# A change to a kernel

A Trainium2 kernel in Tile. Each change is traced through the code before it is run; then its result is given, and at the end why.

## The inputs

From the reference program:

~~~python
kernel_name = 'mk_macaron_d1_jaxref_r4_919c31'
_drawn_inputs = setup_inputs
def setup_inputs(seed: int=0):
    np.random.seed(seed)
    _w = jnp.asarray
    def _L0_attn_setup():
        import jax, jax.numpy as jnp
        import numpy as np
        THETA = 10000.0
        def _rope(x, cos, sin):
            xr = x.reshape(*x.shape[:-1], -1, 2)
            x0, x1 = (xr[..., 0], xr[..., 1])
            o0 = x0 * cos - x1 * sin
            o1 = x0 * sin + x1 * cos
            return jnp.stack([o0, o1], axis=-1).reshape(x.shape)
        key = jax.random.key(seed)
        ks = jax.random.split(key, 7)
        B, S, D = (4, 512, 256)
        sd = 1.0 / np.sqrt(D)
        return {'x': jax.random.normal(ks[0], (B, S, D), dtype=jnp.float32), 'wq_w': jax.random.normal(ks[1], (D, D), dtype=jnp.float32) * sd, 'wq_b': jax.random.normal(ks[2], (D,), dtype=jnp.float32) * 0.01, 'wk_w': jax.random.normal(ks[3], (D, D), dtype=jnp.float32) * sd, 'wk_b': jax.random.normal(ks[4], (D,), dtype=jnp.float32) * 0.01, 'wv_w': jax.random.normal(ks[5], (D, D), dtype=jnp.float32) * sd, 'wv_b': jax.random.normal(ks[6], (D,), dtype=jnp.float32) * 0.01}
    _L0_attn_in = _L0_attn_setup()
    def _L0_ffn_setup():
        import jax, jax.numpy as jnp
        import numpy as np
        DIM = 256
        HIDDEN = 768
        SCALE = 1.0 / 127.0
        def _dequant(w_int, dtype):
            return w_int.astype(dtype) * jnp.asarray(SCALE, dtype)
        key = jax.random.key(seed)
        k_x, k_g, k_u, k_d = jax.random.split(key, 4)
        x = jax.random.normal(k_x, (4, 512, DIM), dtype=jnp.float32)
        w_gate = jax.random.randint(k_g, (HIDDEN, DIM), -127, 128, dtype=jnp.int32)
        w_up = jax.random.randint(k_u, (HIDDEN, DIM), -127, 128, dtype=jnp.int32)
        w_down = jax.random.randint(k_d, (DIM, HIDDEN), -127, 128, dtype=jnp.int32)
        return {'x': x, 'w_gate': w_gate, 'w_up': w_up, 'w_down': w_down}
    _L0_ffn_in = _L0_ffn_setup()
    _d = {'L0_attn_x': _L0_attn_in['x'], 'L0_attn_wq_w': _L0_attn_in['wq_w'], 'L0_attn_wq_b': _L0_attn_in['wq_b'], 'L0_attn_wk_w': _L0_attn_in['wk_w'], 'L0_attn_wk_b': _L0_attn_in['wk_b'], 'L0_attn_wv_w': _L0_attn_in['wv_w'], 'L0_attn_wv_b': _L0_attn_in['wv_b'], 'L0_ffn_w_gate': _L0_ffn_in['w_gate'], 'L0_ffn_w_up': _L0_ffn_in['w_up'], 'L0_ffn_w_down': _L0_ffn_in['w_down']}
    _x0 = _d['L0_attn_x']
    _d['L0_attn_x'] = jax.random.normal(jax.random.fold_in(jax.random.key(seed), 1), (16, 512, 256), dtype=_x0.dtype)
    del _x0
    return _d
def setup_inputs(seed=0):
    import zlib
    import numpy as np
    out = dict(_drawn_inputs(seed))
    spreads = {}
    factors = {'L0_attn_wq_w': 22.76,
     'L0_attn_wq_b': 200.0,
     'L0_attn_wk_w': 22.744,
     'L0_attn_wk_b': 200.0,
     'L0_attn_wv_w': 22.726,
     'L0_attn_wv_b': 200.0}
    for name, (base, spread) in spreads.items():
        noise = np.random.default_rng([zlib.crc32(name.encode()), seed]).standard_normal(out[name].shape)
        drawn = base * np.exp(spread * noise) if base else spread * noise
        out[name] = jnp.asarray(drawn.astype(out[name].dtype))
    for name, factor in factors.items():
        out[name] = (out[name] * factor).astype(out[name].dtype)
    return out
~~~

## The kernel

This version passes the check below.

~~~python
from contextlib import ExitStack
import numpy as np
import concourse.bass as bass
import concourse.tile as tile
from concourse import mybir
from concourse.masks import make_identity
from concourse._compat import with_exitstack
F32 = mybir.dt.float32
F32R = mybir.dt.float32r
I32 = mybir.dt.int32
AF = mybir.ActivationFunctionType
ALU = mybir.AluOpType
AX = mybir.AxisListType
P = 128
Q = 32
NQ = P // Q
B, S, D = 16, 512, 256
HID = 768
NC = S // P
KD = D // P
NH = HID // P
EPS = 1e-5
WSCALE = 1.0 / 127.0
DOWN = 0.5 * WSCALE * WSCALE
QSCALE = 1.0 / 16.0
THETA = 10000.0
EXACT = 4096.0
LAG = 2
@with_exitstack
def macaron_kernel(ctx: ExitStack, tc: tile.TileContext, x, wq, wk, wv, bq, bk, bv, wg, wu, wd, cos, sin, out):
    nc = tc.nc
    const = ctx.enter_context(tc.tile_pool(name="const", bufs=1))
    inputs = ctx.enter_context(tc.tile_pool(name="inputs", bufs=2))
    stat = ctx.enter_context(tc.tile_pool(name="stat", bufs=3))
    scratch = ctx.enter_context(tc.tile_pool(name="scratch", bufs=2, space=bass.MemoryType.DRAM))
    ps_mm = ctx.enter_context(tc.tile_pool(name="ps_mm", bufs=4, space=bass.MemoryType.PSUM))
    ps_tr = ctx.enter_context(tc.tile_pool(name="ps_tr", bufs=2, space=bass.MemoryType.PSUM))
    ps_acc = ctx.enter_context(tc.tile_pool(name="ps_acc", bufs=2, space=bass.MemoryType.PSUM))
    xs = [const.tile([P, NC, D], F32, name=f"x{b}") for b in range(B)]
    wr = {
        "g": const.tile([P, KD, HID], F32R, name="wg_r"),
        "u": const.tile([P, KD, HID], F32R, name="wu_r"),
        "d": const.tile([P, NH, D], F32R, name="wd_r"),
    }
    wq_sb = const.tile([P, KD, 2, P], F32, name="wq_sb")
    wk_sb = const.tile([P, KD, 2, P], F32, name="wk_sb")
    wv_sb = const.tile([P, KD, D], F32, name="wv_sb")
    bq_sb = const.tile([P, 2], F32, name="bq_sb")
    bk_sb = const.tile([P, 2], F32, name="bk_sb")
    bv_sb = const.tile([P, D], F32, name="bv_sb")
    cos_sb = const.tile([P, S], F32, name="cos_sb")
    sin_sb = const.tile([P, S], F32, name="sin_sb")
    weights = {
        "g": wg.rearrange("(k p) h -> p k h", p=P),
        "u": wu.rearrange("(k p) h -> p k h", p=P),
        "d": wd.rearrange("(k p) d -> p k d", p=P),
    }
    def load_x(b, queue):
        queue.dma_start(out=xs[b], in_=x[b].rearrange("(p c) d -> p c d", c=NC))
    stage = ExitStack()
    staged = stage.enter_context(tc.tile_pool(name="staged", bufs=1))
    wi = {w: staged.tile(list(wr[w].shape), I32, name=f"w{w}_i") for w in "gud"}
    load_x(0, nc.sync)
    for w in "gud":
        nc.sync.dma_start(out=wi[w], in_=weights[w])
    for b in range(1, 4):
        load_x(b, nc.sync)
    ident = const.tile([P, P], F32, name="ident")
    make_identity(nc, ident)
    eps = const.tile([P, 1], F32, name="eps")
    nc.gpsimd.memset(eps, EPS)
    one = const.tile([P, 1], F32, name="one")
    nc.gpsimd.memset(one, 1.0)
    stages = [(phase, b) for phase in range(3) for b in range(B)]
    def stats(i):
        b = stages[i][1]
        mv = stat.tile([P, NC, 2], F32, name="mv")
        rstd = stat.tile([P, NC], F32, name="rstd")
        shift = stat.tile([P, NC], F32, name="shift")
        for c in range(NC):
            st = stat.tile([P, 6], F32, name="st", bufs=4)
            nc.vector.bn_stats(st, xs[b][:, c, :])
            nc.vector.bn_aggr(mv[:, c, :], st)
        if i == 0:
            nc.scalar.activation(rstd, mv[:, :, 1], AF.Sqrt, bias=eps, scale=1.0)
            nc.vector.reciprocal(rstd, rstd)
        else:
            var = stat.tile([P, NC], F32, name="var")
            nc.gpsimd.tensor_scalar(var, mv[:, :, 1], EPS, None, ALU.add)
            nc.gpsimd.tensor_scalar(rstd.bitcast(I32), var.bitcast(I32), -0.5, float(0x5F3759DF), ALU.mult, ALU.add)
            for _ in range(3):
                t = stat.tile([P, NC], F32, name="newton")
                nc.gpsimd.tensor_tensor(t, rstd, rstd, ALU.mult)
                nc.gpsimd.tensor_tensor(t, t, var, ALU.mult)
                nc.gpsimd.tensor_scalar(t, t, -0.5, 1.5, ALU.mult, ALU.add)
                nc.gpsimd.tensor_tensor(rstd, rstd, t, ALU.mult)
        nc.gpsimd.tensor_scalar(shift, mv[:, :, 0], -1.0, None, ALU.mult)
        nc.gpsimd.tensor_tensor(shift, shift, rstd, ALU.mult)
        return rstd, shift
    def normed(i, found, pool):
        b = stages[i][1]
        rstd, shift = found
        z = pool.tile([P, NC, D], F32, name="z", bufs=1)
        for c in range(NC):
            nc.scalar.activation(
                z[:, c, :], xs[b][:, c, :], AF.Identity, bias=shift[:, c : c + 1], scale=rstd[:, c : c + 1]
            )
        return z
    def by_tile(t):
        return t.rearrange("p (a c j) -> p c a j", c=NC, j=Q)
    def tiled(t):
        return t.rearrange("p (c a j) -> p c a j", a=NQ, j=Q)
    TURNED = [P, NQ, KD, NC * Q]
    z = normed(0, stats(0), staged)
    high0 = inputs.tile(TURNED, F32R, name="high0", tag="zT_h")
    low0 = inputs.tile(TURNED, F32R, name="low0", tag="zT_l")
    large = stat.tile([P, 3], F32, name="large", bufs=1)
    turns = []
    for n, w in enumerate("gud"):
        nc.vector.tensor_reduce(
            large[:, n : n + 1], wi[w], AX.XY, ALU.max, apply_absolute_value=True
        )
        nc.scalar.copy(wr[w], wi[w])
        if n < KD:
            tr = ps_tr.tile([P, S], F32, name="tr")
            for c in range(NC):
                nc.tensor.transpose(tr[:, bass.ts(c, P)], z[:, c, bass.ts(n, P)], ident)
            seen = lambda t, k=n: t[:, :, k, :].rearrange("p a (c j) -> p c a j", j=Q)
            nc.scalar.copy(seen(high0), tiled(tr))
            turns.append((tr, seen))
    over = stat.tile([P, 3], F32, name="over", bufs=1)
    nc.vector.tensor_scalar(over, large, EXACT, None, ALU.is_gt)
    count = ps_acc.tile([1, 3], F32, name="acc")
    nc.tensor.matmul(count, one, over, start=True, stop=True)
    found = stat.tile([1, 1], F32, name="found", bufs=1)
    nc.vector.tensor_reduce(found, count, AX.X, ALU.add)
    flag = stat.tile([1, 1], I32, name="flag", bufs=1)
    nc.vector.tensor_copy(flag, found)
    for tr, seen in turns:
        nc.vector.tensor_tensor(seen(low0), tiled(tr), seen(high0.bitcast(F32)), ALU.subtract)
    general = nc.values_load(flag, min_val=0, max_val=3 * P)
    stage.close()
    def layers(exact, work, att):
        for b in range(4, B):
            load_x(b, nc.gpsimd)
        nc.gpsimd.dma_start(out=wq_sb, in_=wq.rearrange("(k p) t e -> p k t e", p=P))
        nc.gpsimd.dma_start(out=wk_sb, in_=wk.rearrange("(k p) t e -> p k t e", p=P))
        nc.gpsimd.dma_start(out=wv_sb, in_=wv.rearrange("(k p) e -> p k e", p=P))
        nc.gpsimd.dma_start(out=bq_sb, in_=bq.rearrange("(i t) -> i t", t=2))
        nc.gpsimd.dma_start(out=bk_sb, in_=bk.rearrange("(i t) -> i t", t=2))
        nc.gpsimd.dma_start(out=bv_sb, in_=bv.rearrange("(o d) -> o d", o=1).to_broadcast([P, D]))
        nc.gpsimd.dma_start(out=cos_sb, in_=cos)
        nc.gpsimd.dma_start(out=sin_sb, in_=sin)
        if exact:
            wf = wr
        else:
            wf = {}
            for w in "gud":
                whole = att.tile(list(wr[w].shape), I32, name=f"w{w}_w", bufs=1)
                nc.sync.dma_start(out=whole, in_=weights[w])
                wf[w] = whole.bitcast(F32)
                nc.vector.tensor_copy(wf[w], whole)
        def planes(source, pool, shape, name, bufs, engine, seen=lambda t: t):
            if not exact:
                whole = pool.tile(shape, F32, name=f"{name}_w", tag=f"{name}_h", bufs=bufs)
                nc.scalar.copy(seen(whole), source)
                return [whole]
            high = pool.tile(shape, F32R, name=f"{name}_h", tag=f"{name}_h", bufs=bufs)
            nc.scalar.copy(seen(high), source)
            low = pool.tile(shape, F32R, name=f"{name}_l", tag=f"{name}_l", bufs=bufs)
            engine.tensor_tensor(seen(low), source, seen(high.bitcast(F32)), ALU.subtract)
            return [high, low]
        ready = {}
        def measure(i):
            if i < len(stages):
                ready[i] = stats(i)
        def norm(i):
            if i < len(stages):
                ready[i] = normed(i, ready[i], work)
        def moved(name, blocks, shape, bufs):
            spread = scratch.tile([P, NQ, shape[1] * shape[2] * shape[3] // NQ], F32, name=f"{name}_d")
            nc.sync.dma_start(out=spread, in_=blocks)
            into = work.tile(shape, F32, name=name, bufs=bufs)
            for q in range(NQ):
                nc.sync.dma_start(
                    out=into[q * Q : (q + 1) * Q].rearrange("p a k f -> p a (k f)"),
                    in_=spread[:, q, :].rearrange("(a i) f -> i a f", i=Q),
                )
            return into
        def turn(i):
            if i >= len(stages):
                return
            z = ready[i].rearrange("p c (k q i) -> p c k q i", q=NQ, i=Q)
            blocks = work.tile([P, NQ, KD, NC, Q], F32, name="blocks", bufs=1)
            for k in range(KD):
                nc.vector.transpose(
                    blocks[:, :, k, :, :].rearrange("p q c j -> p c q j"), z[:, :, k, :, :]
                )
            ready[i] = moved("zT", blocks.rearrange("p q k c j -> p q (k c j)"), TURNED, 2)
        def split(i):
            if i < len(stages) and stages[i][0] != 1:
                ready[i] = planes(ready[i], inputs, TURNED, "zT", 2, nc.gpsimd)
        def product(ps, weight, tiles, start, stop):
            for n, t in enumerate(tiles):
                nc.tensor.matmul(
                    ps, weight, t, start=start and n == 0, stop=stop and n == len(tiles) - 1
                )
        def finish(i, accs, last):
            _, b = stages[i]
            for c in range(NC // 2):
                nc.vector.scalar_tensor_tensor(
                    xs[b][:, 2 * c : 2 * c + 2, :],
                    accs[c],
                    DOWN,
                    xs[b][:, 2 * c : 2 * c + 2, :],
                    ALU.mult,
                    ALU.add,
                )
            if last:
                nc.sync.dma_start(out=out[b].rearrange("(p c) d -> p c d", c=NC), in_=xs[b])
        behind = []
        def down_step(n):
            while len(behind) > n:
                behind.pop(0)()
        def ffn(i, last, within=None):
            zT = ready.pop(i)
            accs = []
            def down(h, tiles):
                if not accs:
                    accs.extend(ps_acc.tile([P, 2, D], F32, name="acc") for _ in range(NC // 2))
                for n, t in enumerate(tiles):
                    for c in range(NC):
                        nc.tensor.matmul(
                            accs[c // 2][:, c % 2, :],
                            t[:, bass.ts(c, P)],
                            wf["d"][:, h, :],
                            start=h == 0 and n == 0 and c % 2 == 0,
                            stop=h == NH - 1 and n == len(tiles) - 1,
                            skip_group_check=True,
                        )
                if h == NH - 1:
                    finish(i, accs, last)
            for h in range(NH):
                gate = ps_mm.tile([P, S], F32, name="mm")
                up = ps_mm.tile([P, S], F32, name="mm")
                for ps, w in ((gate, "g"), (up, "u")):
                    for k in range(KD):
                        product(ps, wf[w][:, k, bass.ts(h, P)], [t[:, :, k, :] for t in zT], k == 0, k == KD - 1)
                act = work.tile([P, S], F32, name="act", bufs=3)
                nc.scalar.activation(act, gate, AF.Silu, scale=WSCALE)
                hid = ps_tr.tile([P, S], F32, name="tr")
                nc.vector.tensor_tensor(hid, act, up, ALU.mult)
                tiles = planes(by_tile(hid), work, [P, S], "hT", 5, nc.vector, tiled)
                behind.append(lambda h=h, tiles=tiles: down(h, tiles))
                down_step(LAG)
                if h == 0:
                    measure(i + 2)
                elif h == 1:
                    norm(i + 2)
                elif h == 2:
                    turn(i + 2)
                elif h == 3:
                    split(i + 1)
                    if within:
                        within()
        def queries_keys(i):
            zT = ready[i]
            rotated = []
            for w, bias, name, tag in ((wq_sb, bq_sb, "q", "zT_h"), (wk_sb, bk_sb, "k", "zT_l")):
                pair = []
                for t in range(2):
                    ps = ps_mm.tile([P, S], F32, name="mm")
                    for k in range(KD):
                        nc.tensor.matmul(
                            ps, w[:, k, t, :], zT[:, :, k, :], start=(k == 0), stop=(k == KD - 1)
                        )
                    ts = []
                    for table, tname in ((cos_sb, "c"), (sin_sb, "s")):
                        r = work.tile([P, S], F32, name=f"r{t}{tname}", tag="hT_l", bufs=5)
                        nc.vector.scalar_tensor_tensor(
                            r, ps, bias[:, t : t + 1], table, ALU.add, ALU.mult
                        )
                        ts.append(r)
                    pair.append(ts)
                (ec, es), (oc, os_) = pair
                rot = inputs.tile([P, 2, S], F32, name=f"{name}rot", tag=tag)
                nc.gpsimd.tensor_tensor(rot[:, 0, :], ec, os_, ALU.subtract)
                nc.gpsimd.tensor_tensor(rot[:, 1, :], es, oc, ALU.add)
                rotated.append(rot)
            return rotated
        def values(i):
            zT = ready.pop(i)
            v = att.tile([P, NC, D + 1], F32, name="v", tag="v", bufs=3)
            nc.gpsimd.memset(v[:, :, D : D + 1], 1.0)
            for a in range(NQ):
                ps = ps_acc.tile([P, D], F32, name="acc")
                for k in range(KD):
                    nc.tensor.matmul(ps, zT[:, a, k, :], wv_sb[:, k, :], start=(k == 0), stop=(k == KD - 1))
                nc.vector.tensor_tensor(v[:, a, :D], ps, bv_sb, ALU.add)
            return v
        def probabilities(q, k):
            blocks = att.tile([P, NQ, NC, NQ, Q], F32, name="eblocks", bufs=1)
            for a in range(NQ):
                ps = ps_mm.tile([P, S], F32, name="mm")
                for t in range(2):
                    nc.tensor.matmul(
                        ps, q[:, t, bass.ts(a, P)], k[:, t, :], start=(t == 0), stop=(t == 1)
                    )
                top = stat.tile([P, 1], F32, name="top", bufs=4)
                nc.vector.tensor_reduce(top, ps, AX.X, ALU.max, negate=True)
                e = work.tile([P, S], F32, name="e", tag="hT_h", bufs=5)
                nc.scalar.activation(e, ps, AF.Exp, bias=top, scale=1.0)
                nc.vector.transpose(
                    blocks[:, :, :, a, :].rearrange("p q t j -> p t q j"),
                    e.rearrange("p (t q i) -> p t q i", q=NQ, i=Q),
                )
            return moved("eT", blocks.rearrange("p q t a j -> p q (t a j)"), [P, NC, NC, P], 2)
        def weighted(b, eT, v):
            for c in range(NC):
                ps = ps_tr.tile([P, D + 1], F32, name="tr")
                for j in range(NC):
                    nc.tensor.matmul(ps, eT[:, c, j, :], v[:, j, :], start=(j == 0), stop=(j == NC - 1))
                inv = stat.tile([P, 1], F32, name="inv", bufs=4)
                nc.vector.reciprocal(inv, ps[:, D : D + 1])
                nc.vector.scalar_tensor_tensor(
                    xs[b][:, c, :], ps[:, :D], inv, xs[b][:, c, :], ALU.mult, ALU.add
                )
        if exact:
            ready[0] = [high0, low0]
        else:
            whole = inputs.tile(TURNED, F32, name="whole", tag="zT_h")
            nc.vector.tensor_tensor(whole, high0.bitcast(F32), low0.bitcast(F32), ALU.add)
            ready[0] = [whole]
        for step in (measure, norm, turn):
            step(1)
        rotated = []
        for i in range(B):
            first_of_attention = (lambda: rotated.extend(queries_keys(B))) if i == B - 1 else None
            ffn(i, last=False, within=first_of_attention)
            if i == 0:
                nc.gpsimd.tensor_scalar(wq_sb, wq_sb, QSCALE, None, ALU.mult)
                nc.gpsimd.tensor_scalar(bq_sb, bq_sb, QSCALE, None, ALU.mult)
        down_step(0)
        v = values(B)
        before = None
        for b in range(B):
            eT = probabilities(*rotated)
            for step in (measure, norm, turn):
                step(B + b + 2)
            split(B + b + 1)
            here = (b, eT, v)
            if b + 1 < B:
                rotated = queries_keys(B + b + 1)
                v = values(B + b + 1)
            if before:
                weighted(*before)
            before = here
        for i in range(2 * B, 3 * B):
            ffn(i, last=True, within=(lambda: weighted(*before)) if i == 2 * B else None)
        down_step(0)
    with tc.If(general == 0) as arms:
        with tc.tile_pool(name="work", bufs=2) as work, tc.tile_pool(name="att", bufs=2) as att:
            layers(True, work, att)
    with arms.Else():
        with tc.tile_pool(name="work", bufs=2) as work, tc.tile_pool(name="att", bufs=2) as att:
            layers(False, work, att)
def _rope_tables():
    freq = np.float32(1.0) / np.float32(THETA) ** (np.arange(0, D, 2, dtype=np.float32) / np.float32(D))
    angle = freq[:, None] * np.arange(S, dtype=np.float32)[None, :]
    columns = np.arange(S).reshape(NQ, Q, NC).transpose(0, 2, 1).ravel()
    return [np.ascontiguousarray(f(angle)[:, columns], dtype=np.float32) for f in (np.cos, np.sin)]
def kernel(**inputs):
    import concourse.bacc as bacc
    from concourse.bass_utils import run_bass_kernel_spmd
    given = {k: np.asarray(v) for k, v in inputs.items()}
    def even_odd(w):
        return w.T.reshape(D, D // 2, 2).transpose(0, 2, 1)
    cos, sin = _rope_tables()
    laid = {
        "x": given["L0_attn_x"],
        "wq": even_odd(given["L0_attn_wq_w"]),
        "wk": even_odd(given["L0_attn_wk_w"]),
        "wv": given["L0_attn_wv_w"].T,
        "bq": given["L0_attn_wq_b"],
        "bk": given["L0_attn_wk_b"],
        "bv": given["L0_attn_wv_b"],
        "wg": given["L0_ffn_w_gate"].T,
        "wu": given["L0_ffn_w_up"].T,
        "wd": given["L0_ffn_w_down"].T,
        "cos": cos,
        "sin": sin,
    }
    nc = bacc.Bacc("TRN2", target_bir_lowering=False, num_devices=1)
    arrays, args = {}, []
    for name, a in laid.items():
        a = np.ascontiguousarray(a)
        arrays[f"in_{name}_dram"] = a
        args.append(
            nc.dram_tensor(f"in_{name}_dram", a.shape, mybir.dt.from_np(a.dtype), kind="ExternalInput").ap()
        )
    args.append(nc.dram_tensor("out_dram", (B, S, D), F32, kind="ExternalOutput").ap())
    with tile.TileContext(nc) as tc:
        macaron_kernel(tc, *args)
    r = run_bass_kernel_spmd(nc, [arrays], core_ids=[0])
    return r.results[0]["out_dram"]
~~~

## The check

Each version is built for the chip and then run in the instruction-level simulator with its race detector on. The run must end, and the outputs must be finite and agree with the reference within bounds. A version can fail by a data race, a semaphore race, a deadlock, NaN or inf, wrong values, a read of memory that it has not written, or a refusal by the build. The simulator fills memory that was never written with NaN and refuses most reads of bytes that still belong to an earlier tile. Tile gives a tile its slot at its first write; tiles of one tag take their slots in the order in which the code first writes them, while other ready work may be reordered; a deadlock over slots is found when the kernel is built. The race detector takes semaphore waits and drains, with what follows from them, as order. Queue order serves between TensorE's matmuls and transposes, except in the row-tile case below; on another engine it does not order a compute instruction's write after an earlier compute instruction's read, whatever the distance. It also counts as data races, when nothing orders them, two engines on one PSUM bank and 32-partition quadrant, reads included; two matmuls from different row tiles of one tiling mode into one bank and quadrant; and two Pool instructions in which different Q7 cores both read or both write the same 16 partitions, the cores being counted from each operand's start partition. A wait on an engine's compute instruction covers its earlier compute instructions. Most reads of SBUF or PSUM bytes last written under another tensor's name are refused, padding included.

## Change 1, to the kernel above

~~~diff
--- before.py
+++ after.py
@@ -30,7 +30,6 @@
 def macaron_kernel(ctx: ExitStack, tc: tile.TileContext, x, wq, wk, wv, bq, bk, bv, wg, wu, wd, cos, sin, out):
     nc = tc.nc
     const = ctx.enter_context(tc.tile_pool(name="const", bufs=1))
-    inputs = ctx.enter_context(tc.tile_pool(name="inputs", bufs=2))
     stat = ctx.enter_context(tc.tile_pool(name="stat", bufs=3))
     scratch = ctx.enter_context(tc.tile_pool(name="scratch", bufs=2, space=bass.MemoryType.DRAM))
     ps_mm = ctx.enter_context(tc.tile_pool(name="ps_mm", bufs=4, space=bass.MemoryType.PSUM))
@@ -55,38 +54,46 @@
         "u": wu.rearrange("(k p) h -> p k h", p=P),
         "d": wd.rearrange("(k p) d -> p k d", p=P),
     }
-    def load_x(b, queue):
-        queue.dma_start(out=xs[b], in_=x[b].rearrange("(p c) d -> p c d", c=NC))
+    def load_x(b):
+        nc.sync.dma_start(out=xs[b], in_=x[b].rearrange("(p c) d -> p c d", c=NC))
+    order = ExitStack()
+    order.enter_context(tc.manual_schedule())
     stage = ExitStack()
     staged = stage.enter_context(tc.tile_pool(name="staged", bufs=1))
     wi = {w: staged.tile(list(wr[w].shape), I32, name=f"w{w}_i") for w in "gud"}
-    load_x(0, nc.sync)
+    load_x(0)
     for w in "gud":
         nc.sync.dma_start(out=wi[w], in_=weights[w])
     for b in range(1, 4):
-        load_x(b, nc.sync)
-    ident = const.tile([P, P], F32, name="ident")
-    make_identity(nc, ident)
+        load_x(b)
     eps = const.tile([P, 1], F32, name="eps")
     nc.gpsimd.memset(eps, EPS)
     one = const.tile([P, 1], F32, name="one")
     nc.gpsimd.memset(one, 1.0)
+    root = stat.tile([P, 1], F32, name="root", bufs=1)
+    nc.scalar.activation(root, eps, AF.Sqrt)
+    ident = const.tile([P, P], F32, name="ident")
+    make_identity(nc, ident)
     stages = [(phase, b) for phase in range(3) for b in range(B)]
-    def stats(i):
-        b = stages[i][1]
-        mv = stat.tile([P, NC, 2], F32, name="mv")
-        rstd = stat.tile([P, NC], F32, name="rstd")
-        shift = stat.tile([P, NC], F32, name="shift")
-        for c in range(NC):
-            st = stat.tile([P, 6], F32, name="st", bufs=4)
-            nc.vector.bn_stats(st, xs[b][:, c, :])
-            nc.vector.bn_aggr(mv[:, c, :], st)
-        if i == 0:
-            nc.scalar.activation(rstd, mv[:, :, 1], AF.Sqrt, bias=eps, scale=1.0)
-            nc.vector.reciprocal(rstd, rstd)
-        else:
+    class Norm:
+        def __init__(self, i, pool):
+            self.x = xs[stages[i][1]]
+            self.mv = stat.tile([P, NC, 2], F32, name="mv")
+            self.rstd = stat.tile([P, NC], F32, name="rstd")
+            self.shift = stat.tile([P, NC], F32, name="shift")
+            self.pool, self.z = pool, None
+        def measure(self, tiles):
+            for c in tiles:
+                st = stat.tile([P, 6], F32, name="st", bufs=4)
+                nc.vector.bn_stats(st, self.x[:, c, :])
+                nc.vector.bn_aggr(self.mv[:, c, :], st)
+        def root(self):
+            nc.scalar.activation(self.rstd, self.mv[:, :, 1], AF.Sqrt, bias=eps, scale=1.0)
+            nc.vector.reciprocal(self.rstd, self.rstd)
+        def newton(self):
+            rstd = self.rstd
             var = stat.tile([P, NC], F32, name="var")
-            nc.gpsimd.tensor_scalar(var, mv[:, :, 1], EPS, None, ALU.add)
+            nc.gpsimd.tensor_scalar(var, self.mv[:, :, 1], EPS, None, ALU.add)
             nc.gpsimd.tensor_scalar(rstd.bitcast(I32), var.bitcast(I32), -0.5, float(0x5F3759DF), ALU.mult, ALU.add)
             for _ in range(3):
                 t = stat.tile([P, NC], F32, name="newton")
@@ -94,63 +101,84 @@
                 nc.gpsimd.tensor_tensor(t, t, var, ALU.mult)
                 nc.gpsimd.tensor_scalar(t, t, -0.5, 1.5, ALU.mult, ALU.add)
                 nc.gpsimd.tensor_tensor(rstd, rstd, t, ALU.mult)
-        nc.gpsimd.tensor_scalar(shift, mv[:, :, 0], -1.0, None, ALU.mult)
-        nc.gpsimd.tensor_tensor(shift, shift, rstd, ALU.mult)
-        return rstd, shift
-    def normed(i, found, pool):
-        b = stages[i][1]
-        rstd, shift = found
-        z = pool.tile([P, NC, D], F32, name="z", bufs=1)
-        for c in range(NC):
-            nc.scalar.activation(
-                z[:, c, :], xs[b][:, c, :], AF.Identity, bias=shift[:, c : c + 1], scale=rstd[:, c : c + 1]
-            )
-        return z
+        def shifts(self):
+            nc.gpsimd.tensor_scalar(self.shift, self.mv[:, :, 0], -1.0, None, ALU.mult)
+            nc.gpsimd.tensor_tensor(self.shift, self.shift, self.rstd, ALU.mult)
+        def norm(self, tiles):
+            if self.z is None:
+                self.z = self.pool.tile([P, NC, D], F32, name="z", bufs=1)
+            for c in tiles:
+                nc.scalar.activation(
+                    self.z[:, c, :],
+                    self.x[:, c, :],
+                    AF.Identity,
+                    bias=self.shift[:, c : c + 1],
+                    scale=self.rstd[:, c : c + 1],
+                )
     def by_tile(t):
         return t.rearrange("p (a c j) -> p c a j", c=NC, j=Q)
     def tiled(t):
         return t.rearrange("p (c a j) -> p c a j", a=NQ, j=Q)
     TURNED = [P, NQ, KD, NC * Q]
-    z = normed(0, stats(0), staged)
-    high0 = inputs.tile(TURNED, F32R, name="high0", tag="zT_h")
-    low0 = inputs.tile(TURNED, F32R, name="low0", tag="zT_l")
+    def turned_on_tensor(z, k):
+        tr = ps_tr.tile([P, S], F32, name="tr")
+        for c in range(NC):
+            nc.tensor.transpose(tr[:, bass.ts(c, P)], z[:, c, bass.ts(k, P)], ident)
+        return tr
+    def chunk(t, k):
+        return t[:, :, k, :].rearrange("p a (c j) -> p c a j", j=Q)
+    first = Norm(0, staged)
+    first.measure(range(NC))
+    first.root()
+    first.shifts()
+    first.norm(range(NC))
+    high0 = const.tile(TURNED, F32R, name="high0")
+    low0 = const.tile(TURNED, F32R, name="low0")
     large = stat.tile([P, 3], F32, name="large", bufs=1)
-    turns = []
     for n, w in enumerate("gud"):
         nc.vector.tensor_reduce(
             large[:, n : n + 1], wi[w], AX.XY, ALU.max, apply_absolute_value=True
         )
-        nc.scalar.copy(wr[w], wi[w])
-        if n < KD:
-            tr = ps_tr.tile([P, S], F32, name="tr")
-            for c in range(NC):
-                nc.tensor.transpose(tr[:, bass.ts(c, P)], z[:, c, bass.ts(n, P)], ident)
-            seen = lambda t, k=n: t[:, :, k, :].rearrange("p a (c j) -> p c a j", j=Q)
-            nc.scalar.copy(seen(high0), tiled(tr))
-            turns.append((tr, seen))
+    turns = [turned_on_tensor(first.z, k) for k in range(KD)]
+    nc.scalar.copy(wr["g"], wi["g"])
+    for k, tr in enumerate(turns):
+        nc.scalar.copy(chunk(high0, k), tiled(tr))
+    nc.scalar.copy(wr["u"], wi["u"])
     over = stat.tile([P, 3], F32, name="over", bufs=1)
     nc.vector.tensor_scalar(over, large, EXACT, None, ALU.is_gt)
     count = ps_acc.tile([1, 3], F32, name="acc")
     nc.tensor.matmul(count, one, over, start=True, stop=True)
+    def low(k):
+        nc.vector.tensor_tensor(chunk(low0, k), tiled(turns[k]), chunk(high0.bitcast(F32), k), ALU.subtract)
+    low(0)
     found = stat.tile([1, 1], F32, name="found", bufs=1)
     nc.vector.tensor_reduce(found, count, AX.X, ALU.add)
     flag = stat.tile([1, 1], I32, name="flag", bufs=1)
     nc.vector.tensor_copy(flag, found)
-    for tr, seen in turns:
-        nc.vector.tensor_tensor(seen(low0), tiled(tr), seen(high0.bitcast(F32)), ALU.subtract)
+    low(1)
+    nc.scalar.copy(wr["d"], wi["d"])
+    order.close()
     general = nc.values_load(flag, min_val=0, max_val=3 * P)
     stage.close()
     def layers(exact, work, att):
-        for b in range(4, B):
-            load_x(b, nc.gpsimd)
-        nc.gpsimd.dma_start(out=wq_sb, in_=wq.rearrange("(k p) t e -> p k t e", p=P))
-        nc.gpsimd.dma_start(out=wk_sb, in_=wk.rearrange("(k p) t e -> p k t e", p=P))
-        nc.gpsimd.dma_start(out=wv_sb, in_=wv.rearrange("(k p) e -> p k e", p=P))
-        nc.gpsimd.dma_start(out=bq_sb, in_=bq.rearrange("(i t) -> i t", t=2))
-        nc.gpsimd.dma_start(out=bk_sb, in_=bk.rearrange("(i t) -> i t", t=2))
-        nc.gpsimd.dma_start(out=bv_sb, in_=bv.rearrange("(o d) -> o d", o=1).to_broadcast([P, D]))
-        nc.gpsimd.dma_start(out=cos_sb, in_=cos)
-        nc.gpsimd.dma_start(out=sin_sb, in_=sin)
+        constants = [
+            (wq_sb, wq.rearrange("(k p) t e -> p k t e", p=P)),
+            (wk_sb, wk.rearrange("(k p) t e -> p k t e", p=P)),
+            (wv_sb, wv.rearrange("(k p) e -> p k e", p=P)),
+            (bq_sb, bq.rearrange("(i t) -> i t", t=2)),
+            (bk_sb, bk.rearrange("(i t) -> i t", t=2)),
+            (bv_sb, bv.rearrange("(o d) -> o d", o=1).to_broadcast([P, D])),
+            (cos_sb, cos),
+            (sin_sb, sin),
+        ]
+        def load(i):
+            if i + 4 < B:
+                load_x(i + 4)
+            if i < len(constants):
+                nc.sync.dma_start(out=constants[i][0], in_=constants[i][1])
+            if i == len(constants):
+                nc.gpsimd.tensor_scalar(wq_sb, wq_sb, QSCALE, None, ALU.mult)
+                nc.gpsimd.tensor_scalar(bq_sb, bq_sb, QSCALE, None, ALU.mult)
         if exact:
             wf = wr
         else:
@@ -164,19 +192,26 @@
             if not exact:
                 whole = pool.tile(shape, F32, name=f"{name}_w", tag=f"{name}_h", bufs=bufs)
                 nc.scalar.copy(seen(whole), source)
-                return [whole]
+                return [whole], lambda: None
             high = pool.tile(shape, F32R, name=f"{name}_h", tag=f"{name}_h", bufs=bufs)
             nc.scalar.copy(seen(high), source)
             low = pool.tile(shape, F32R, name=f"{name}_l", tag=f"{name}_l", bufs=bufs)
-            engine.tensor_tensor(seen(low), source, seen(high.bitcast(F32)), ALU.subtract)
-            return [high, low]
-        ready = {}
-        def measure(i):
+            return [high, low], lambda: engine.tensor_tensor(
+                seen(low), source, seen(high.bitcast(F32)), ALU.subtract
+            )
+        norms, ready = {}, {}
+        def measure(i, tiles):
             if i < len(stages):
-                ready[i] = stats(i)
-        def norm(i):
+                if i not in norms:
+                    norms[i] = Norm(i, work)
+                norms[i].measure(tiles)
+        def newton(i):
             if i < len(stages):
-                ready[i] = normed(i, ready[i], work)
+                norms[i].newton()
+                norms[i].shifts()
+        def norm(i, tiles):
+            if i < len(stages):
+                norms[i].norm(tiles)
         def moved(name, blocks, shape, bufs):
             spread = scratch.tile([P, NQ, shape[1] * shape[2] * shape[3] // NQ], F32, name=f"{name}_d")
             nc.sync.dma_start(out=spread, in_=blocks)
@@ -190,7 +225,7 @@
         def turn(i):
             if i >= len(stages):
                 return
-            z = ready[i].rearrange("p c (k q i) -> p c k q i", q=NQ, i=Q)
+            z = norms.pop(i).z.rearrange("p c (k q i) -> p c k q i", q=NQ, i=Q)
             blocks = work.tile([P, NQ, KD, NC, Q], F32, name="blocks", bufs=1)
             for k in range(KD):
                 nc.vector.transpose(
@@ -199,7 +234,8 @@
             ready[i] = moved("zT", blocks.rearrange("p q k c j -> p q (k c j)"), TURNED, 2)
         def split(i):
             if i < len(stages) and stages[i][0] != 1:
-                ready[i] = planes(ready[i], inputs, TURNED, "zT", 2, nc.gpsimd)
+                ready[i], rest = planes(ready[i], work, TURNED, "zT", 2, nc.gpsimd)
+                rest()
         def product(ps, weight, tiles, start, stop):
             for n, t in enumerate(tiles):
                 nc.tensor.matmul(
@@ -222,7 +258,7 @@
         def down_step(n):
             while len(behind) > n:
                 behind.pop(0)()
-        def ffn(i, last, within=None):
+        def ffn(i, last, beside):
             zT = ready.pop(i)
             accs = []
             def down(h, tiles):
@@ -246,23 +282,66 @@
                 for ps, w in ((gate, "g"), (up, "u")):
                     for k in range(KD):
                         product(ps, wf[w][:, k, bass.ts(h, P)], [t[:, :, k, :] for t in zT], k == 0, k == KD - 1)
-                act = work.tile([P, S], F32, name="act", bufs=3)
+                act = work.tile([P, S], F32, name="act", bufs=2)
                 nc.scalar.activation(act, gate, AF.Silu, scale=WSCALE)
                 hid = ps_tr.tile([P, S], F32, name="tr")
                 nc.vector.tensor_tensor(hid, act, up, ALU.mult)
-                tiles = planes(by_tile(hid), work, [P, S], "hT", 5, nc.vector, tiled)
+                beside(h)
+                tiles, rest = planes(by_tile(hid), work, [P, S], "hT", 5, nc.vector, tiled)
+                rest()
                 behind.append(lambda h=h, tiles=tiles: down(h, tiles))
+                beside(h + 0.5)
                 down_step(LAG)
+        def steady(i, within=None):
+            def beside(h):
                 if h == 0:
-                    measure(i + 2)
+                    split(i + 1)
+                    turn(i + 2)
+                    load(i)
                 elif h == 1:
-                    norm(i + 2)
-                elif h == 2:
-                    turn(i + 2)
-                elif h == 3:
-                    split(i + 1)
-                    if within:
-                        within()
+                    measure(i + 3, (0, 1))
+                elif h == 1.5:
+                    measure(i + 3, (2, 3))
+                    newton(i + 3)
+                elif h == 4:
+                    norm(i + 3, (0, 1))
+                elif h == 5:
+                    norm(i + 3, (2, 3))
+                elif h == 3.5 and within:
+                    within()
+            return beside
+        def opening(h):
+            if h == 0:
+                measure(1, range(NC))
+                newton(1)
+                load(0)
+            elif h == 1:
+                measure(2, range(NC))
+                newton(2)
+                norm(1, range(NC))
+            elif h == 2:
+                measure(3, range(NC))
+                newton(3)
+            elif h == 2.5:
+                z = norms.pop(1).z
+                trs = [turned_on_tensor(z, k) for k in range(KD)]
+                if exact:
+                    ready[1] = [work.tile(TURNED, F32R, name=f"zT_{n}", tag=f"zT_{n}") for n in "hl"]
+                else:
+                    ready[1] = [work.tile(TURNED, F32, name="zT_w", tag="zT_h")]
+                for k, tr in enumerate(trs):
+                    nc.scalar.copy(chunk(ready[1][0], k), tiled(tr))
+                    if exact:
+                        high, low = ready[1]
+                        nc.vector.tensor_tensor(
+                            chunk(low, k), tiled(tr), chunk(high.bitcast(F32), k), ALU.subtract
+                        )
+            elif h == 3:
+                norm(2, range(NC))
+            elif h == 4:
+                turn(2)
+            elif h == 5:
+                norm(3, range(NC))
         def queries_keys(i):
             zT = ready[i]
             rotated = []
@@ -276,19 +355,19 @@
                         )
                     ts = []
                     for table, tname in ((cos_sb, "c"), (sin_sb, "s")):
-                        r = work.tile([P, S], F32, name=f"r{t}{tname}", tag="hT_l", bufs=5)
+                        r = work.tile([P, S], F32, name=f"r{t}{tname}", tag="rope", bufs=6 if exact else 4)
                         nc.vector.scalar_tensor_tensor(
                             r, ps, bias[:, t : t + 1], table, ALU.add, ALU.mult
                         )
                         ts.append(r)
                     pair.append(ts)
                 (ec, es), (oc, os_) = pair
-                rot = inputs.tile([P, 2, S], F32, name=f"{name}rot", tag=tag)
+                rot = work.tile([P, 2, S], F32, name=f"{name}rot", tag=tag)
                 nc.gpsimd.tensor_tensor(rot[:, 0, :], ec, os_, ALU.subtract)
                 nc.gpsimd.tensor_tensor(rot[:, 1, :], es, oc, ALU.add)
                 rotated.append(rot)
             return rotated
-        def values(i):
+        def values(i, beside=lambda a: None):
             zT = ready.pop(i)
             v = att.tile([P, NC, D + 1], F32, name="v", tag="v", bufs=3)
             nc.gpsimd.memset(v[:, :, D : D + 1], 1.0)
@@ -297,9 +376,17 @@
                 for k in range(KD):
                     nc.tensor.matmul(ps, zT[:, a, k, :], wv_sb[:, k, :], start=(k == 0), stop=(k == KD - 1))
                 nc.vector.tensor_tensor(v[:, a, :D], ps, bv_sb, ALU.add)
+                beside(a)
             return v
         def probabilities(q, k):
             blocks = att.tile([P, NQ, NC, NQ, Q], F32, name="eblocks", bufs=1)
+            waiting = []
+            def turn_one():
+                a, e = waiting.pop(0)
+                nc.vector.transpose(
+                    blocks[:, :, :, a, :].rearrange("p q t j -> p t q j"),
+                    e.rearrange("p (t q i) -> p t q i", q=NQ, i=Q),
+                )
             for a in range(NQ):
                 ps = ps_mm.tile([P, S], F32, name="mm")
                 for t in range(2):
@@ -310,11 +397,11 @@
                 nc.vector.tensor_reduce(top, ps, AX.X, ALU.max, negate=True)
                 e = work.tile([P, S], F32, name="e", tag="hT_h", bufs=5)
                 nc.scalar.activation(e, ps, AF.Exp, bias=top, scale=1.0)
-                nc.vector.transpose(
-                    blocks[:, :, :, a, :].rearrange("p q t j -> p t q j"),
-                    e.rearrange("p (t q i) -> p t q i", q=NQ, i=Q),
-                )
-            return moved("eT", blocks.rearrange("p q t a j -> p q (t a j)"), [P, NC, NC, P], 2)
+                if waiting:
+                    turn_one()
+                waiting.append((a, e))
+            turn_one()
+            return moved("eT", blocks.rearrange("p q t a j -> p q (t a j)"), [P, NC, NC, P], 2 if exact else 1)
         def weighted(b, eT, v):
             for c in range(NC):
                 ps = ps_tr.tile([P, D + 1], F32, name="tr")
@@ -328,42 +415,48 @@
         if exact:
             ready[0] = [high0, low0]
         else:
-            whole = inputs.tile(TURNED, F32, name="whole", tag="zT_h")
+            whole = work.tile(TURNED, F32, name="whole", tag="zT_h")
             nc.vector.tensor_tensor(whole, high0.bitcast(F32), low0.bitcast(F32), ALU.add)
             ready[0] = [whole]
-        for step in (measure, norm, turn):
-            step(1)
         rotated = []
         for i in range(B):
-            first_of_attention = (lambda: rotated.extend(queries_keys(B))) if i == B - 1 else None
-            ffn(i, last=False, within=first_of_attention)
-            if i == 0:
-                nc.gpsimd.tensor_scalar(wq_sb, wq_sb, QSCALE, None, ALU.mult)
-                nc.gpsimd.tensor_scalar(bq_sb, bq_sb, QSCALE, None, ALU.mult)
+            within = (lambda: rotated.extend(queries_keys(B))) if i == B - 1 else None
+            ffn(i, False, opening if i == 0 else steady(i, within))
         down_step(0)
         v = values(B)
         before = None
         for b in range(B):
+            i = B + b
             eT = probabilities(*rotated)
-            for step in (measure, norm, turn):
-                step(B + b + 2)
-            split(B + b + 1)
+            split(i + 1)
             here = (b, eT, v)
             if b + 1 < B:
-                rotated = queries_keys(B + b + 1)
-                v = values(B + b + 1)
+                rotated = queries_keys(i + 1)
+                def beside(a):
+                    if a == 0:
+                        measure(i + 3, (0, 1))
+                    elif a == 2:
+                        measure(i + 3, (2, 3))
+                v = values(i + 1, beside)
+            else:
+                measure(i + 3, range(NC))
+            turn(i + 2)
+            newton(i + 3)
             if before:
                 weighted(*before)
+            norm(i + 3, range(NC))
             before = here
         for i in range(2 * B, 3 * B):
-            ffn(i, last=True, within=(lambda: weighted(*before)) if i == 2 * B else None)
+            ffn(i, True, steady(i, (lambda: weighted(*before)) if i == 2 * B else None))
         down_step(0)
     with tc.If(general == 0) as arms:
         with tc.tile_pool(name="work", bufs=2) as work, tc.tile_pool(name="att", bufs=2) as att:
-            layers(True, work, att)
+            with tc.manual_schedule():
+                layers(True, work, att)
     with arms.Else():
         with tc.tile_pool(name="work", bufs=2) as work, tc.tile_pool(name="att", bufs=2) as att:
-            layers(False, work, att)
+            with tc.manual_schedule():
+                layers(False, work, att)
 def _rope_tables():
     freq = np.float32(1.0) / np.float32(THETA) ** (np.arange(0, D, 2, dtype=np.float32) / np.float32(D))
     angle = freq[:, None] * np.arange(S, dtype=np.float32)[None, :]
~~~

### Trace

1. The diff, hunk by hunk.
- Pool `inputs` is removed.
- `load_x` moves to `nc.sync`; the prologue is wrapped in `tc.manual_schedule()`; a `root` tile is added; `stats` and `normed` become class `Norm` (tags `mv`, `rstd`, `shift`, bufs 3; `z`, bufs 1).
- `high0` and `low0` move to `const`; prologue copies are reordered; constant loads move into `load(i)`.
- `planes` returns a deferred subtract; `norms` is added; tags `zT_h` and `zT_l` move to `work`.
- `ffn` gains `beside`; `act` drops to bufs 2; `steady` and `opening` look three stages ahead; `opening` takes two `tr` tiles.
- Rope tiles get tag `rope` (6 or 4); `rot` moves to `work`; the `e` transposes lag by one; `eT` has bufs `2 if exact else 1`.
- The attention loop is reordered; both arms run under `manual_schedule`.

2. Which arm runs? Weights lie in -127..127, below `EXACT`, so `general` is 0 and the exact arm runs. Both arms are traced and built, so a slot cycle in either stops the build.

3. Prologue. `root` reads `eps` after its memset. The two `turns` fill both `ps_tr` slots and are freed by `low(0)` and `low(1)`; `count` sits in `ps_acc`. `high0` is written for both k before `low` reads it.

4. Loads. `opening` calls `load(0)` (x4, `wq_sb`); `steady(i)` at h=0 loads x(i+4) up to i=11 (x15) and constants 1 to 7. The scaling runs at i=8, after `bq_sb` (i=3), and before `queries_keys(16)` at i=15. `measure(i + 3)` at h=1 reads x(i+3), loaded one stage earlier. For i of 32 and more `load` does nothing.

5. Does the longer lookahead read `xs` too early? Stage 16 (b=0) is measured in `ffn(13)`; `finish(0)` ran in `ffn(1)`. Stage 31 is measured at b=12, after `down_step(0)`. Stage 32 (x0) is measured at b=13, long after `weighted(0)` at b=1. Stage 47 (x15) is measured in `ffn(44)`, after `weighted(15)` in `ffn(32)`. Stage 35 (x3) is measured in `ffn(32)`. Each read follows its update in code order.

6. Tag `z`, one slot. `norm(1)` at h=1, read by transposes at h=2.5; `norm(2)` at h=3, `turn(2)` at h=4; `norm(3)` at h=5, `turn(3)` in `ffn(1)` h=0; `norm(4)` at h=4. In attention, `ffn(15)` ends with `norm(18)`, and b=0 runs `turn(18)` before `norm(19)`. At b=15, `turn(33)` precedes `norm(34)`, and `ffn(32)` turns 34. Reader always precedes the next writer.

7. Tag `zT`, two slots. `turn(2)` takes one; `ffn(1)` h=0 splits 2 and then turns 3. In `ffn(14)`, `split(15)` frees zT15 before `turn(16)`. In `ffn(15)`, `turn(17)` makes zT16 and zT17 live; `values(16)` frees 16. At b=0, `values(17)` precedes `turn(18)`. At b=14 `turn(32)`; at b=15 `split(32)` then `turn(33)`. Two slots suffice.

8. Tag `zT_h`, two slots. `ready[1]` is tile one, `split(2)` in `ffn(1)` tile two, `split(3)` in `ffn(2)` waits on `ffn(1)` matmuls, all earlier. In `ffn(15)`, `qrot` of stage 16 takes the slot of zT14's plane. At b=0, `qrot` 17 takes zT15's slot; at b=1 it waits on `probabilities` of b=0. At b=15, `split(32)` takes the slot of `qrot` 30; `split(33)` that of `qrot` 31. Each release lies earlier in code. In the Else arm `whole` and `ready[1]` fill both, and `split(2)` waits on `ffn(0)`, also earlier.

9. Tag `tr` in `opening`, exact arm. At h=2.5 `hid` of h=2 has been read by `rest()`, so `trs` take both slots after `hid` 1 and 2. `hid` of h=3 waits on the copy and subtract of `trs[0]`, written before it. `weighted` at h=3.5 likewise follows `rest()`. No cycle here.

10. Tag `rope`, four slots in the Else arm. The q pair writes four tiles, both `rot` ops read them, then the k pair reuses them. `rot` needs a `zT_h` or `zT_l` slot, free by step 8. Tags `hT_h` (5) and `e`: the lagged transpose holds at most two `e` tiles live.

11. Tag `eT` in the Else arm, one slot: `2 if exact else 1`. At b=0, `eT = probabilities(*rotated)` writes eT0 through `into`, and `before` is None, so nothing reads it. At b=1, `probabilities` writes eT1 by `nc.sync.dma_start(out=into[...])`; its slot frees only when `weighted(0)` has read eT0, and `weighted(*before)` comes later in the same trip. Is that a cycle? It is if `weighted(0)` depends on anything behind that DMA on the sync queue.

12. Following it. After the eT1 DMAs, trip b=1 issues `queries_keys(18)`, `values(18)`, then `turn(19)`: VectorE transposes into `blocks` (freed by `turn(18)`'s spread DMA, issued in trip b=0, before the stall), and `moved` DMAs on sync, behind the stall. `newton` runs on GpSimd. `weighted(0)` needs eT0, v of stage 16, a `tr` slot and VectorE. zT18 was loaded in trip b=0. Tag `v` has 3 slots: v16, v17, v18 fit. TensorE and VectorE reach `weighted(0)` without any sync DMA issued after the stall, so eT0 is released and the sync queue resumes.

13. Trip b=2 against that stall. `probabilities` writes `eblocks` after eT1's spread DMA, issued ahead of the stalled one. `queries_keys(19)` needs zT19, loaded once `weighted(0)` finished. eT2's DMAs wait on `weighted(1)`, which needs eT1, landed; `queries_keys(19)` comes before it and needs zT19, whose DMAs precede eT2's in the queue. At b=15, eT15 waits on `weighted(14)`; `split(32)` uses zT32 from trip 14. Engine queues alone form no cycle. But under `manual_schedule` the name implies issue in written order, where eT1's first write needs a slot whose release is written later. The body of `manual_schedule` is not printed, so whether the builder can look ahead to that release is not shown.

14. The same pattern elsewhere? `eT` in the exact arm with 2 slots: eT2 waits on `weighted(0)`, in trip b=1, earlier. `v`: v19 at b=2 waits on `weighted(0)`, earlier. `acc`, 2 slots: `values(16)` follows `down_step(0)`; `accs` of stage i+1 follow `finish(i)`. `mv`, `rstd`: at most two live. Only the Else `eT` needs a later release.

15. Space per partition, exact arm. `const`: xs 65536, wr 18432, wq/wk/wv 6144, bv 1024, cos/sin 4096, ident 512, high0/low0 8192, small about 128: 104064. `work`: zT_h, zT_l, zT 24576; z 4096; blocks 4096; act 4096; hT_h, hT_l 20480; rope 12288; eT 16384: 86016. `att`: v 12384, eblocks 8192: 20576. Sum 210656, plus `stat` near 1 KiB. The Trainium skill's page "SBUF — State Buffer" puts usable space near 208 KiB; about 1 KiB spare. Else arm: add 18432 of weights, drop hT_l 10240, rope 4096, eT 8192, so it is smaller by 4096.

16. Weighing. Data order holds and space fits narrowly. The riskiest new access is the eT1 write in the Else arm, into one slot still held by eT0, read only by the later `weighted(*before)`. At run time the queues resolve it, but in a schedule fixed in written order the write comes with no free slot and its release not yet issued, and a deadlock over slots is found at the build, which covers both arms. That fault ranks first; lack of space ranks second. The forecast is a slot deadlock at the build.

Verdict before the run: it deadlocks (chance of passing: 36 in 100).

### Result

The version passed the check. It also gave the right result on a Trainium2 chip.

## Why change 1 passed

A near version deadlocked:

~~~text
DeadlockException: Deadlock detected!
Tile zT_h_512 (needed by I-513, InstTensorCopy from kernel.py::198) is waiting for a slot of tag 'zT_h' (without tag= or offset=, a tile's tag is its name) of pool 'inputs' (bufs=2); all of that tag's slots are held by high0_152, zT_h_384.
If the tiles on a line above must be live at the same time, raise bufs= for their tag or give some of them another tag.
  line 496, in kernel: with tile.TileContext(nc) as tc:
~~~

From that version to this one (the hunks that bear on the fault; 5 others are left out):

~~~diff
--- before.py
+++ after.py
@@ -31,5 +31,4 @@
     nc = tc.nc
     const = ctx.enter_context(tc.tile_pool(name="const", bufs=1))
-    inputs = ctx.enter_context(tc.tile_pool(name="inputs", bufs=2))
     stat = ctx.enter_context(tc.tile_pool(name="stat", bufs=3))
     scratch = ctx.enter_context(tc.tile_pool(name="scratch", bufs=2, space=bass.MemoryType.DRAM))
@@ -134,6 +133,6 @@
     first.shifts()
     first.norm(range(NC))
-    high0 = inputs.tile(TURNED, F32R, name="high0", tag="zT_h")
-    low0 = inputs.tile(TURNED, F32R, name="low0", tag="zT_l")
+    high0 = const.tile(TURNED, F32R, name="high0")
+    low0 = const.tile(TURNED, F32R, name="low0")
     large = stat.tile([P, 3], F32, name="large", bufs=1)
     for n, w in enumerate("gud"):
@@ -236,5 +235,5 @@
         def split(i):
             if i < len(stages) and stages[i][0] != 1:
-                ready[i], rest = planes(ready[i], inputs, TURNED, "zT", 2, nc.gpsimd)
+                ready[i], rest = planes(ready[i], work, TURNED, "zT", 2, nc.gpsimd)
                 rest()
         def product(ps, weight, tiles, start, stop):
@@ -328,7 +327,7 @@
                 trs = [turned_on_tensor(z, k) for k in range(KD)]
                 if exact:
-                    ready[1] = [inputs.tile(TURNED, F32R, name=f"zT_{n}", tag=f"zT_{n}") for n in "hl"]
+                    ready[1] = [work.tile(TURNED, F32R, name=f"zT_{n}", tag=f"zT_{n}") for n in "hl"]
                 else:
-                    ready[1] = [inputs.tile(TURNED, F32, name="zT_w", tag="zT_h")]
+                    ready[1] = [work.tile(TURNED, F32, name="zT_w", tag="zT_h")]
                 for k, tr in enumerate(trs):
                     nc.scalar.copy(chunk(ready[1][0], k), tiled(tr))
~~~

The tightest place is tag `zT_h`, with two slots. `opening` fills one with `ready[1]`, and `split(i + 1)` at h=0 of `ffn(1)` needs another while `ffn(1)` still reads the first. `high0 = const.tile(TURNED, F32R, name="high0")` keeps that second slot free.

The near version had `high0` in `inputs` under `tag="zT_h"`. Its message shows `zT_h_512` waiting on `high0_152` and `zT_h_384`, likely the `split(2)` plane, `high0` and `ready[1]`. `high0` is likely held past `ffn(0)` because it is written before `tc.If` and read inside it; the message does not say so. `ready[1]` frees only after the matmuls of h=5. Those need `mm` slots, which the later Silu activations free, and these likely sit behind the stalled copy on ScalarE. The Trainium skill's page "PSUM — Partial Sum Buffer" states that this queue is strict FIFO.

The rule comes from the message and the code: a slot wait deadlocks when every holder's release depends on work queued behind the waiter. The earlier kernel had the same `high0` line. It was likely protected by having no `tc.manual_schedule()`, so other work could be ordered ahead of the copy (not run).

The one-slot `eT` of the Else arm waits on sync, and `weighted(*before)` needs nothing issued behind that wait. The build accepted it. With weights within ±127, that arm's values were not run.

The trace in hindsight. Step 16 went wrong: "in a schedule fixed in written order the write comes with no free slot and its release not yet issued". It assumed, without checking, that the builder treats any release written later as a deadlock. Step 13 had admitted that `manual_schedule` is not printed, yet the verdict rested on it.

The printed code had already closed the question in steps 12 and 13. The waiter is `nc.sync.dma_start(out=into[...])`, while `weighted` runs on TensorE and VectorE. Its inputs eT0 and v16 were already written, zT18 was loaded a trip earlier, and `blocks` was freed before the stall. No cycle exists, so the forecast should have been a pass.

Step 8 counted `zT_h` correctly but never said that the count holds only because `high0` left the tag. The second fault, lack of space, is absent: the sum of 210656 bytes recounts correctly and the build accepted it.

To carry over. When a change cuts `bufs` or moves tiles between pools under a fixed order, list every holder of the tag, including tiles made before `tc.If` and read in an arm. Call it a deadlock if each holder's release depends on the waiting write or on work queued behind it, and not merely because that release is written later.
